# A change to a kernel

A Trainium2 kernel in raw Bass. Each change is traced through the code before it is run; then its result is given, and at the end why.

## The inputs

The reference program's inputs, by name, type and shape:

~~~text
L0_attn_x: float32 [4, 1024, 256]
L0_attn_Wq: float32 [1024, 256]
L0_attn_Wk: float32 [1024, 256]
L0_attn_Wv: float32 [1024, 256]
L0_attn_Wout: float32 [256, 1024]
L0_attn_betas: float32 [1, 16, 1, 64]
L0_ffn_w_gate: float32 [704, 256]
L0_ffn_w_up: float32 [704, 256]
L0_ffn_w_down: float32 [256, 704]
L0_c: float32 [4, 256]
L0_wmod: float32 [256, 1536]
L1_attn_W_q: float32 [256, 256]
L1_attn_b_q: float32 [256]
L1_attn_W_k: float32 [256, 256]
L1_attn_b_k: float32 [256]
L1_attn_W_v: float32 [256, 256]
L1_attn_b_v: float32 [256]
L1_attn_W_o: float32 [256, 256]
L1_attn_b_o: float32 [256]
L1_ffn_w_gate: float32 [704, 256]
L1_ffn_w_up: float32 [704, 256]
L1_ffn_w_down: float32 [256, 704]
L1_c: float32 [4, 256]
L1_wmod: float32 [256, 1536]
~~~

## The kernel

This version passes the check below. Parts that the changes do not touch are left out, as marked.

~~~python
import concourse.bass as bass
from concourse import mybir
from contextlib import ExitStack
import numpy as np
f32 = mybir.dt.float32
bf16 = mybir.dt.bfloat16
i32 = mybir.dt.int32
f32r = mybir.dt.float32r
ALU = mybir.AluOpType
ACT = mybir.ActivationFunctionType
AXX = mybir.AxisListType.X
D = 256
# ... lines 13 to 15 left out
NS = T // 128
NT = NS * NB
NH = 16
FF = 704
# ... lines 20 to 29 left out
EXACT = float(np.float32((1 / 6 / SIXTH) ** 2))
class Count:
    def __init__(self):
        self.n = 0
    def up(self, by=1):
        self.n += by
        return by
class Turns:
    def __init__(self, banks):
        self.banks, self.n, self.freed, self.of = banks, 0, {}, {}
    def take(self, key, sem, value):
        at = self.n % len(self.banks)
        self.n += 1
        self.of[key] = self.banks[at], self.freed.get(at)
        self.freed[at] = (sem, value)
class Banks:
    def __init__(self, banks):
        self.banks, self.n, self.freed, self.of = list(banks), 0, {}, {}
        self.last = {b: b - len(self.banks) for b in self.banks}
    def take(self, key, sem, value, among=None):
        at = min(among or self.banks, key=lambda b: self.last[b])
        self.last[at] = self.n
        self.n += 1
        self.of[key] = at, self.freed.get(at)
        self.freed[at] = (sem, value)
class Shared:
    pass
def by_block(a):
    return a.rearrange("p (b k) -> p b k", k=16)
def spread(a, blocks):
    return a.unsqueeze(2).to_broadcast([128, blocks, 16])
def build(nc, A, out):
    top = ExitStack()
    with top:
        def alloc(ctx, name, shape, dt=f32):
            return ctx.enter_context(nc.sbuf_tensor(name, shape, dt))
        made = {}
        def sem(name):
            if name not in made:
                made[name] = top.enter_context(nc.semaphore(name))
            return made[name]
        g = Shared()
        g.nc, g.A, g.alloc, g.sem, g.top = nc, A, alloc, sem, top
# ... lines 73 to 142 left out
NIT = NS * 2
def slots(it):
    return [(it // 2) * NB + 2 * (it % 2) + half for half in range(2)]
def gate_attended(g, dve, it, ps, to):
    dve.wait_ge(g.sem("a_product"), it + 1)
    for half, slot in enumerate(slots(it)):
        dve.tensor_tensor(to[:, half, :], ps[half][:, 0:D], g.MODR[:, 0, slot % NB, :], ALU.mult).then_inc(g.sem("a_y_gated"), 1)
# ... lines 150 to 157 left out
def segment_attention(g, W):
# ... lines 159 to 164 left out
    with ExitStack() as ctx:
# ... lines 166 to 203 left out
        NAT, WT = PW[:, 0:768], PW[:, 768:2 * 768]
# ... lines 205 to 208 left out
        ROWS = [MP[0:NB, :, :].rearrange("p h v -> p (h v)"), PW[0:NB, 0:6 * D]]
# ... lines 210 to 214 left out
        s_modr = g.sem("modr_in")
        s_x = [g.sem(f"x_in{n}") for n in range(4)]
        s_w = {w: g.sem(f"a_w{w}_in") for w in "vkqo"}
        s_ce, s_silu, s_col, s_colc, s_row, s_rows = (g.sem("mod_" + n) for n in ("exp", "silu", "col", "col_read", "row", "rows_ready"))
        s_vst = [g.sem(f"a_v_stored{n}") for n in range(2)]
        w_in, w_out = g.sem("fw_in"), g.sem("fw_out")
        w_v, w_s, w_t, w_q, w_x, w_c = (g.sem("fw_" + n) for n in ("scaled", "steps", "magnitude", "quantized", "turned", "copied"))
        s_pk, s_pq, s_ts, s_qk, s_tr, s_mm, s_xt, s_qs, s_sl, s_dm, s_pv, s_bt, s_am, s_y = (
            g.sem("a_" + n) for n in ("keys", "queries", "sk_turned", "scores", "p_turned", "new_mem", "x_turned", "q_sums",
                                      "selected", "z_spread", "values", "attended", "mem_read", "product"))
        s_pke, s_pkc, s_pqc, s_pqe, s_tsc, s_mmc, s_ht, s_pvc, s_ex, s_ptc, s_oc, s_gce = (
            g.sem("a_" + n) for n in ("keys_exp", "keys_copied", "queries_copied", "queries_exp", "sk_copied", "new_copied", "h_ready",
                                      "values_copied", "exp", "pt_copied", "att_copied", "gates_exp"))
        s_pks, s_pqs, s_mx, s_rc, s_xn, s_rk, s_mp, s_rf, s_rp, s_sq, s_yt, s_init, s_gr3 = (
            g.sem("a_" + n) for n in ("sk_ready", "sq_ready", "maxima", "sums", "x_normed", "gate_z", "mp_ready", "q_sums_read",
# ... lines 230 to 238 stand in the diff
            return [w for w in work_at.get(step, []) if (it + 1 < NIT or w[0] != "pv") and (piece(it) is not None or w[0] != "wt") and (it == 0 or w[0] != "row")]
        def turns_of_piece(m, half):
            layer, n, h = PIECES_FF[m]
            w = piece_width(h)
            if n < 2:
                return [(a * 128, min(128, w - t * 128), t * D + k * 128, 128) for a, (t, k) in enumerate(((t, k) for t in ((0, 1), (2,))[half] for k in range(KT)))]
            return [(a * 128, 128, t * w + k * 128, min(128, w - k * 128)) for a, (k, t) in enumerate(((k, t) for k in ((0, 1), (2,))[half] for t in range(2)))]
        turns = Banks(range(6))
# ... lines 247 to 253 stand in the diff
                    turns.take(("y", it - 1, half), s_yt, it * 2 - 1 + half)
            else:
                for n in range(4):
                    turns.take(("pv", -1, n), s_pvc, n + 1)
                for n in range(2):
                    turns.take(("row", 0, n), s_rows, 1)
            for n in range(4):
                turns.take(("ts", it, n), s_tsc, it * 4 + n + 1)
            for n in range(4):
                turns.take(("pq", it, n), s_pqs, it * 4 + n + 1, range(2) if n < 2 else range(2, 6))
# ... lines 264 to 269 stand in the diff
                    done = {"mm": (s_mmc, it * 4 + n + 1), "qs": (s_rf, it + 1), "pv": (s_pvc, it * 4 + n + 5),
                            "sl": (s_sq, it * 4 + n + 1), "mp": (s_mp, it * 2 + n + 1), "wt": (w_c, 2 * (piece(it) or 0) + n + 1), "row": (s_rows, 2)}[kind]
                    turns.take((kind, it, n), *done, range(2, 6))
                if step in (-1, 1, 3, 5):
                    q = (step + 1) // 2
                    for half in range(2):
                        turns.take(("qk", it, 2 * q + half), s_ex, it * 8 + 2 * q + 2, [half])
        turns.take(("xq", 0, 0), g.sem("f_xq_copied"), 1)
        def bank(kind, it, n):
            return g.banks[turns.of[kind, it, n][0]]
        done = SKT[:, :, :].rearrange("p h q -> p (h q)"), SK[:, :, :, :].rearrange("p h a v -> p (h a v)")
        ahead = first_rows(g, 0, done[1], done[0][:, 0:2 * D], SW[:, 0:4 * XB], bank("xq", 0, 0))
        xs = A["x"].rearrange("(b s p) d -> s p b d", b=NB, p=128)
        def x_of(s):
            return s if s < 2 else 2 if s < 4 else 3
        def by_chunk(t, n):
            return t[:, :, :].rearrange("p h (t c) -> p h t c", c=16)[:, :, :, 4 * n:4 * n + 4]
        with nc.Block() as block:
            @block.sync
            def _(sp):
# ... lines 290 to 324 left out
                for it in range(NIT):
# ... lines 326 to 361 left out
                for n in range(2):
                    sp.wait_ge(s_vst[n], 32 * NIT)
                for part in range(1, 4):
                    load_modulation(g, sp, 0, part)
                for n, s_used in enumerate((s_pk, s_pq)):
                    sp.wait_ge(s_used, 4 * NIT)
# ... lines 368 to 370 left out
            def _(pe):
                def take(kind, it, n):
                    at, freed = turns.of[kind, it, n]
                    if freed:
                        pe.wait_ge(*freed)
                    return g.banks[at]
# ... lines 377 to 383 left out
                def project(w, kind, it, n, signal):
                    ps = take(kind, it, n)
                    view = ps[:, :].rearrange("p (h t c) -> p c h t", h=NH, c=4) if w == "k" else ps[:, :].rearrange("p (h c t) -> p c h t", h=NH, c=4)
                    for ci in range(4):
                        c = 4 * n + ci
                        for half in range(2):
                            for k in range(KT):
                                mm = pe.matmul(view[64 * half:64 * half + 64, ci, :, :], W[w][:, k, c * DK:(c + 1) * DK], HT[:, k, half, :],
                                               start=(k == 0), stop=(k == KT - 1))
                    mm.then_inc(signal, 1)
                def project_rows(it, n):
                    ps = take("pv", it, n)
# ... lines 396 to 400 left out
                def scores(it, q):
# ... lines 402 to 405 left out
                    for hh in range(4):
                        for half in range(2):
                            sl = slice(64 * half, 64 * half + 64)
                            mm = pe.matmul(ps[half][:, hh * 128:(hh + 1) * 128], QT[sl, 4 * q + hh, :], KTR[sl, 4 * q + hh, :], start=True, stop=True)
                    mm.then_inc(s_qk, 1)
                def products(it, lo=0, hi=16):
                    ps = [take("y", it, half) for half in range(2)] if it + 1 < NIT else g.banks[6:8]
                    pe.wait_ge(s_oc, it * 4 + 4)
                    for c in range(lo, hi):
                        for half in range(2):
                            sl = slice(64 * half, 64 * half + 64)
                            mm = pe.matmul(ps[half][:, 0:D], ATT[sl, c, :], WO[sl, c, :], start=(c == 0), stop=(c == 15))
# ... lines 418 to 421 left out
                    pe.wait_ge(s_silu, 1)
                    pe.wait_ge(s_wma, 32)
                    for n in range(4):
                        for k in range(KT):
                            mm = pe.matmul(ps[:, n * NB:(n + 1) * NB], WM[0][k][:, n * 128:(n + 1) * 128], SILU[:, 0, k, :], start=(k == 0), stop=(k == KT - 1))
                    mm.then_inc(s_col, 1)
                def modulation_rows(n):
                    ps = take("row", 0, n)
                    layer, c0 = (0, 2 * D + n * 512) if n < 2 else (1, (n - 2) * 512)
                    for k in range(KT):
                        mm = pe.matmul(ps[0:NB, :], SILU[:, layer, k, :], WM[layer][k][:, c0:c0 + 512], start=(k == 0), stop=(k == KT - 1))
                    mm.then_inc(s_row, 1)
                modulation_columns()
                pe.wait_ge(s_id, 16)
                turn_x(-1)
# ... lines 437 to 443 stand in the diff
                        products(it - 1)
                    else:
                        pe.wait_ge(s_wl, 1)
                        for n in range(4):
                            project_rows(-1, n)
                        pe.wait_ge(s_wmb, 64)
                        for n in range(2):
                            modulation_rows(n)
                    pe.wait_ge(s_pks, it * 4 + 4)
                    for gr in range(4):
                        ps = take("ts", it, gr)
                        for hh in range(4):
                            mm = pe.transpose(ps[:, hh * 128:(hh + 1) * 128], SKT[:, 4 * gr + hh, :], IDENT[:, :])
                        mm.then_inc(s_ts, 1)
                    if it == 0:
                        pe.wait_ge(s_w["q"], 16)
                    for n in range(4):
                        project("q", "pq", it, n, s_pq)
                    if it == 0:
                        pe.wait_ge(s_const, 80)
                        pe.wait_ge(s_selc, 1)
                        pe.wait_ge(s_init, 1)
# ... lines 466 to 471 stand in the diff
                            pe.wait_ge(s_nr, it * 8 + gr + 1)
                            for n in range(4):
                                mm = pe.transpose(ps[:, n * 128:(n + 1) * 128], EX[:, gr % NEX, n, :], IDENT[:, :])
                            mm.then_inc(s_tr, 1)
                        for kind, n in between(it, step):
                            if kind == "mm":
                                ps = take(kind, it, n)
                                pe.wait_ge(s_tsc, it * 4 + n + 1)
                                pe.wait_ge(s_vin, 32 * (it + 1))
                                for hh in range(4):
                                    h = 4 * n + hh
                                    for half in range(2):
                                        mm = pe.matmul(ps[64 * half:64 * half + 64, hh * 65:(hh + 1) * 65], SK[:, h, half, :], V[:, h, half, :], start=True, stop=True)
                                mm.then_inc(s_mm, 1)
                            elif kind == "qs":
# ... lines 487 to 492 left out
                            elif kind == "pv":
                                project_rows(it, n)
                            elif kind == "row":
                                modulation_rows(n)
                            elif kind == "sl":
# ... lines 498 to 502 left out
                            elif kind == "wt":
# ... lines 504 to 508 left out
                            elif kind == "mp":
# ... lines 510 to 529 left out
                        if step >= 6 and step % 2 == 0:
# ... lines 531 to 534 left out
                            for hh in range(4):
                                for half in range(2):
                                    h, sl = 4 * q + hh, slice(64 * half, 64 * half + 64)
                                    mm = pe.matmul(ps[sl, hh * 128:(hh + 1) * 128], MP[sl, h, :], SQ[sl, h, :], start=False, stop=True, skip_group_check=True)
                            mm.then_inc(s_am, 1)
                products(NIT - 1, 0, 12)
                take("xq", 0, 0)
                ahead.turn(pe, 0)
                products(NIT - 1, 12, 16)
            @block.scalar
            def _(act):
                def columns(it):
# ... lines 547 to 555 left out
                    done.then_inc(s_ht, 1)
                    act.wait_ge(s_ht, it + 2)
                    act.activation(HP[0][:, :, :, :], HT[:, :, :, :], ACT.Copy).then_inc(s_hh, 1)
                def stage(it, n):
                    use = 2 * (it + 1) + n // 2
                    act.wait_ge(s_pv, it * 4 + n + 5)
                    if use:
                        act.wait_ge(s_vst[n % 2], 16 * use)
                    act.activation(VN[:, n % 2, :], bank("pv", it, n)[:, :], ACT.Copy).then_inc(s_pvc, 1)
# ... lines 565 to 570 left out
                def copy_piece(m, half, ps):
# ... lines 572 to 576 left out
                    if n < 2 and half == 0:
                        to, src = WT[:, :].rearrange("p (k t c) -> p t k c", k=KT, t=3)[:, 0:2], ps[:, :].rearrange("p (t k c) -> p t k c", t=2, k=KT)
                    elif n < 2:
                        to, src = WT[:, :].rearrange("p (k c) -> p k c", k=KT)[:, :, 256:256 + w], ps[:, 0:256].rearrange("p (k c) -> p k c", k=KT)[:, :, 0:w]
                    elif half == 0:
                        to, src = WT[:, 0:512], ps[:, :]
                    else:
                        to, src = WT[0:w, 512:768], ps[0:w, 0:256]
                    act.activation(to, src, ACT.Copy, scale=EXACT).then_inc(w_c, 1)
# ... lines 586 to 602 left out
                for it in range(NIT):
                    for n in range(4):
                        src = bank("pk", it, n)[:, :].rearrange("p (h t c) -> p h t c", h=NH, c=4)
                        act.wait_ge(s_pk, it * 4 + n + 1)
                        act.activation(by_chunk(SKT, n), src, ACT.Exp).then_inc(s_pke, 1)
                        act.activation(by_chunk(KTR, n), src, ACT.Copy).then_inc(s_pkc, 1)
                    if it == 0:
                        for n in range(4):
                            stage(-1, n)
# ... lines 612 to 616 left out
                    for n in range(4):
                        src = bank("pq", it, n)[:, :].rearrange("p (h c) -> p h c", h=NH)
                        act.wait_ge(s_pq, it * 4 + n + 1)
                        act.activation(SQ[:, :, 32 * n:32 * n + 32], src, ACT.Exp).then_inc(s_pqe, 1)
                        if n == 0 and it:
                            act.wait_ge(s_y, it)
                        act.activation(QT[:, :, 32 * n:32 * n + 32], src, ACT.Copy, scale=SEG_SCALE).then_inc(s_pqc, 1)
                    if it + 1 < NIT:
                        columns(it)
                    for step in range(-1, 13):
                        if 0 <= step < 8:
                            for hh in range(2):
                                for half in range(2):
                                    n, col = 2 * half + hh, 2 * (step % 2) + hh
                                    if n == 0 and step % 2 == 0:
                                        act.wait_ge(s_mx, it * 4 + step // 2 + 1)
# ... lines 633 to 638 stand in the diff
                            if it * 8 + gr >= 2:
                                act.wait_ge(s_bt, it * 8 + gr - 1)
                            act.activation(PT[:, gr % 2, :, :].rearrange("p n q -> p (n q)"), bank("tr", it, gr)[:, :], ACT.Copy).then_inc(s_ptc, 1)
                        if it == NIT - 1 and step == 8:
                            ahead.normalize(act, 0)
                        if step >= 6 and step % 2 == 0:
                            q = (step - 6) // 2
                            act.wait_ge(s_am, it * 4 + q + 1)
                            act.activation(ATT[:, :, 32 * q:32 * q + 32].rearrange("p c (h t) -> p h c t", t=8),
                                           g.banks[6 + q % 2][:, :].rearrange("p (h c t) -> p h c t", h=4, t=8), ACT.Copy).then_inc(s_oc, 1)
                        for kind, n in between(it, step):
                            if kind == "mm":
                                act.wait_ge(s_mm, it * 4 + n + 1)
# ... lines 652 to 658 stand in the diff
                        if it == NIT - 1 and step == 11:
                            ahead.magnitude(act, 0)
                ahead.copy(act, 0)
            @block.vector
            def _(dve):
                def normalize(it):
                    for half, slot in enumerate(slots(it)):
                        done = dve.tensor_scalar(XN[:, half, :], X[:, slot, :], MV[:, slot, 0:1], RS[:, slot:slot + 1], ALU.subtract, ALU.mult)
                    done.then_inc(s_xn, 1)
                def rows_low(it):
                    dve.wait_ge(s_hh, it + 2)
                    if it >= 0:
                        dve.wait_ge(s_pv, it * 4 + 4)
                    dve.tensor_tensor(HP[1][:, :, :, :], HT[:, :, :, :], HP[0][:, :, :, :], ALU.subtract).then_inc(s_hl, 1)
                def invert_memory(it):
                    dve.wait_ge(s_mmc, it * 4 + 4)
# ... lines 675 to 710 left out
                def signed_least(to, ps):
# ... lines 712 to 718 left out
                    return dve.scalar_tensor_tensor(to, G2, -1.0, G1, ALU.add, ALU.mult)
                def modulation_rows(layer):
                    first = 2 * layer
                    dve.wait_ge(s_row, 2 + 3 * layer)
                    for part in range(2 - first, 6):
# ... lines 724 to 726 left out
                        to = ROWS[layer][:, (part + first - 2) * D:(part + first - 1) * D]
                        if part in (2, 5):
                            done = signed_least(to, ps)
                            if part == 2:
                                done.then_inc(g.dves, g.dve.up())
                        else:
                            dve.tensor_scalar(to, ps, float(part in (1, 4)), None, ALU.add)
# ... lines 734 to 760 left out
                for it in range(NIT):
                    for n in range(4):
                        src = bank("pk", it, n)[:, :].rearrange("p (h t c) -> p h t c", h=NH, c=4)
# ... lines 764 to 768 left out
                        dve.scalar_tensor_tensor(sk, src, 0.0, sk, ALU.max, ALU.add).then_inc(s_pks, 1)
# ... lines 770 to 780 left out
                    if it == NIT - 1:
# ... lines 782 to 790 left out
                    if it + 1 < NIT:
                        rows_low(it)
                    for step in range(-1, 13):
                        if 1 <= step < 9:
                            gr = step - 1
                            dve.wait_ge(s_ex, it * 8 + gr + 1)
                            dve.tensor_reduce(SM[:, 4 * gr:4 * gr + 4], EX[:, gr % NEX, :, :], AXX, ALU.add).then_inc(g.dves, g.dve.up())
                            dve.wait_ge(g.dves, g.dve.n)
                            if it:
                                dve.wait_ge(s_nr, it * 8 - 8 + gr + 1)
                            dve.reciprocal(RC[:, 4 * gr:4 * gr + 4], SM[:, 4 * gr:4 * gr + 4]).then_inc(s_rc, 1)
                        if step in (0, 2, 4, 6):
                            q = step // 2
                            at = turns.of["qk", it, 2 * q][0]
                            dve.wait_ge(s_qk, it * 4 + q + 1)
                            dve.tensor_reduce(MX[:, 8 * q:8 * q + 8].rearrange("p (a h) -> p a h", a=2),
                                              g.PSUM[:, at:at + 2, :].rearrange("p a (h k) -> p a h k", k=128), AXX, ALU.max, negate=True).then_inc(s_mx, 1)
                        if step == 1:
                            invert_memory(it)
                            invert_sums(it, bank("qs", it, 0))
                        if step == 2:
# ... lines 812 to 818 stand in the diff
                            ps = bank(kind, it, n)
                            if kind == "sl":
                                dve.wait_ge(s_sl, it * 4 + n + 1)
                                dve.tensor_tensor(SQ[:, 4 * n:4 * n + 4, :], SQ[:, 4 * n:4 * n + 4, :], ps[:, :].rearrange("p (h q) -> p h q", h=4), ALU.mult).then_inc(s_sq, 1)
                            elif kind == "mp":
                                dve.wait_ge(s_dm, it * 2 + n + 1)
                                if it:
                                    dve.wait_ge(s_am, it * 4)
                                elif n == 0:
                                    dve.wait_ge(s_rst, 32)
                                dve.tensor_tensor(MP[:, 8 * n:8 * n + 8, :], ps[:, :].rearrange("p (h v) -> p h v", v=DK), MEM[:, it % 2, 8 * n:8 * n + 8, 0:DK], ALU.mult).then_inc(s_mp, 1)
                        if it == NIT - 1 and step == 9:
                            dve.wait_ge(s_modr, 16 * 4 + 16 * 2 * NB)
                            ahead.modulate(dve, 0)
                        if it == NIT - 1 and step == 11:
                            ahead.round(dve, 0)
# ... lines 835 to 838 left out
            def _(pool):
# ... lines 840 to 856 left out
                for it in range(NIT):
# ... lines 858 to 895 left out
def over_scale(dve, to, src, blocks, small):
    return dve.tensor_tensor(by_block(to), by_block(src), spread(small[:, blocks:2 * blocks], blocks), ALU.mult)
def steps_of(g, dve, to, mag, v):
    dve.scalar_tensor_tensor(to, mag, LEAST, v, ALU.max, ALU.add).then_inc(g.dves, g.dve.up())
    dve.wait_ge(g.dves, g.dve.n)
    return dve.scalar_tensor_tensor(to, mag, LEAST, to, ALU.max, ALU.subtract)
# ... lines 902 to 910 left out
    at = tiles_of(P)
# ... lines 912 to 978 left out
class OutTiles:
# ... lines 980 to 994 left out
    def project(self, pe, t):
        pe.wait_ge(self.o_at, t + 1)
        for k in range(KT):
            mm = pe.matmul(self.product(t), self.AT[:, t % 2, k, :], self.g.WOG[:, t // NS, k, :], start=(k == 0), stop=(k == KT - 1))
        mm.then_inc(self.o_p, 1)
# ... lines 1000 to 1022 left out
def feed_forward(g, layer, out=None):
    nc, A, X, MV, RS, IDENT, MODR, PSUM = g.nc, g.A, g.X, g.MV, g.RS, g.IDENT, g.MODR, g.PSUM
    lo, hi = layer * NPAIR, layer * NPAIR + NPAIR
    with ExitStack() as ctx:
# ... lines 1027 to 1049 left out
        s_ht, s_si, s_xc, s_hc = (sem(n) for n in ("h_magnitude", "silu", "xq_copied", "hq_copied"))
# ... lines 1051 to 1059 left out
        with nc.Block() as block:
# ... lines 1061 to 1078 left out
            def _(pe):
# ... lines 1080 to 1132 left out
                for P in range(lo, hi + 1):
                    t = out_tile(P)
                    if P < hi:
# ... lines 1136 to 1139 left out
                        if t is not None:
                            attended.project(pe, t)
# ... lines 1142 to 1155 left out
            def _(act):
# ... lines 1157 to 1161 left out
                def magnitude_h(P):
# ... lines 1163 to 1165 left out
                    act.activation(th, hh, ACT.Abs, scale=MAGIC).then_inc(s_ht, 1)
# ... lines 1167 to 1173 left out
                def magnitude_tile(P, e):
                    sl = slice(e * FF, (e + 1) * FF)
# ... lines 1176 to 1178 left out
                    act.activation(th[:, sl], hh[:, sl], ACT.Abs, scale=MAGIC).then_inc(s_ht, 1)
# ... lines 1180 to 1189 left out
                for P in range(lo, hi + 1):
# ... lines 1191 to 1201 left out
                    elif P - 1 != split:
# ... lines 1203 to 1225 left out
            def _(dve):
# ... lines 1227 to 1236 left out
                def round_h(P):
                    dve.wait_ge(s_ht, P + 1 + more)
# ... lines 1239 to 1241 left out
                def scale_tile(P, e):
                    sl = hh[:, e * FF:(e + 1) * FF]
                    dve.wait_ge(s_h, 2 * P + e + 1)
                    scale_of(g, dve, sl, HB, SH[:, 2 * HB * e:2 * HB * (e + 1)], (s_hq, P + more) if e == 0 else None)
                    over_scale(dve, sl, sl, HB, SH[:, 2 * HB * e:2 * HB * (e + 1)]).then_inc(s_hv, 1)
                def round_tile(P, e):
                    sl = slice(e * FF, (e + 1) * FF)
                    dve.wait_ge(s_ht, P + e + 1 + more)
                    if e == 0:
                        dve.wait_ge(s_hq, P + more)
                    steps_of(g, dve, ah[:, sl], th[:, sl], hh[:, sl]).then_inc(s_hs, 1)
# ... lines 1253 to 1343 left out
GROUPS = NB * NG
QCH = 512
# ... lines 1346 to 1351 left out
        at, out = 0, []
# ... lines 1353 to 1377 left out
def split_high(g, act):
    act.wait_ge(g.w_in, 80)
    for to, w in ((g.WQP, g.C1["WQK"]), (g.WVP, g.C1["WV1"])):
        act.activation(to[0][:, :, :], w[:, :, :], ACT.Copy).then_inc(g.sem("b_w_high"), 1)
def split_low(g, dve, n):
    to, w = ((g.WQP, g.C1["WQK"]), (g.WVP, g.C1["WV1"]))[n]
    dve.wait_ge(g.w_in, 80)
    dve.wait_ge(g.sem("b_w_high"), n + 2)
    dve.tensor_tensor(to[1][:, :, :], w[:, :, :], to[0][:, :, :], ALU.subtract).then_inc(g.sem("b_w_low"), 1)
class ProjectionRows:
    def __init__(self, g, XN, HF, bank):
        self.g, self.XN, self.HF, self.bank = g, XN, HF, bank
        self.s_xn, self.s_xt, self.s_hr, self.s_ht, self.s_hl, self.s_pv = (g.sem("b_" + n) for n in ("x_normed", "x_turned", "h_rest", "h_high", "h_low", "values"))
# ... lines 1391 to 1399 left out
    def turn(self, pe, hs, take=None):
# ... lines 1401 to 1407 left out
    def high(self, act, hs):
        g, b = self.g, hs // 2
        for k in range(KT):
# ... lines 1411 to 1413 left out
            act.activation(g.HT[hs % 2][0][:, k, :], self.bank(hs, k)[:, :], ACT.Identity, bias=g.MODC[1][:, 0, k, b:b + 1], scale=g.MODC[1][:, 1, k, b:b + 1]).then_inc(self.s_ht, 1)
    def rest(self, act, hs):
        g, b = self.g, hs // 2
        if hs:
            act.wait_ge(self.s_hl, NIT + hs * 2)
        for k in range(KT):
            act.wait_ge(self.s_ht, NIT + hs * 2 + k + 1)
# ... lines 1421 to 1442 left out
def causal_projections(g, VA, parts):
    nc = g.nc
    BQK, COS, SIN = (g.C1[n] for n in ("BQK", "COS", "SIN"))
    WQP, WVP = g.WQP, g.WVP
    with ExitStack() as tmp:
# ... lines 1448 to 1452 left out
        s_p, s_pv = (g.sem("b_" + n) for n in ("projected", "values"))
# ... lines 1454 to 1464 left out
        turns = Banks(range(8))
        turns.freed[0], turns.last[0] = (g.sem("f_y_added"), NPAIR + 1), 0
        for n in range(NP):
            hs = n // 4
            among = range(4) if n >= LAST_UNITS else range(6) if n >= MAX_FROM - 1 else None
            for ab in range(formed(n)):
                turns.take(("p", n, ab), s_t, turned(n) + (ab + 1 if formed(n) == 2 else 3), among)
            if n % 4 == 0 and hs + 1 < 2 * NB:
                for k in range(KT):
                    turns.take(("ht", hs + 1, k), s_hl, NIT + (hs + 1) * 2 + k + 1, among)
            for place in range(3 if n % 4 == 3 else 1):
                if place:
                    turns.take(("v", hs, place - 1), s_v, hs * 2 + place, among)
                for u in first_units(n, place):
                    for a in range(2):
                        turns.take(("mx", u, a), g.sem("c_maxima"), u + 1, [2 * first_pair(u) + a])
# ... lines 1481 to 1483 left out
        def bank(*key):
            return g.banks[turns.of[key][0]]
        rows = causal_rows(g, HF, lambda hs, k: bank("ht", hs, k))
        with nc.Block(no_gpsimd_drain=True) as block:
# ... lines 1488 to 1500 left out
            def _(pe):
                def take(*key):
                    at, freed = turns.of[key]
                    if freed:
                        pe.wait_ge(*freed)
                    return g.banks[at]
# ... lines 1507 to 1515 left out
                for n in range(NP):
                    hs = n // 4
                    j, w, mt = PIECES[n % 8]
                    if n % 4 == 0:
                        pe.wait_ge(s_hl, NIT + hs * 2 + 2)
# ... lines 1521 to 1561 left out
            def _(dve):
# ... lines 1563 to 1565 left out
                for n in range(NP):
# ... lines 1567 to 1577 left out
                    else:
                        for half in range(2):
                            at, to = slice(64 * half, 64 * half + 64), slice(64 - 64 * half, 128 - 64 * half)
                            dve.scalar_tensor_tensor(TB[to, n % 2, :], bank("p", n, 0)[at, :], BQK[at, col:col + 1], SIN[at, cols], ALU.add, ALU.mult).then_inc(s_t, 1)
# ... lines 1582 to 1630 left out
NST = len(STEPS)
# ... lines 1632 to 1642 left out
MAX_FROM, LAST_UNITS = 17, 8 * NB - 4
# ... lines 1644 to 1650 left out
class CausalMaxima:
# ... lines 1652 to 1656 left out
    def scores(self, pe, gr, u, ps):
# ... lines 1658 to 1662 left out
        if t < 4:
            for a in range(2):
                for b, c0, h, k0, width in places(t, heads):
                    sl = slice(64 * (h % 2), 64 * (h % 2) + 64)
                    mm = pe.matmul(ps[:, b, c0 + width - 128:c0 + width], self.g.IDH[sl, a, :], self.g.MUH[sl, a, :], start=False, stop=True, skip_group_check=True)
        mm.then_inc(self.s_ms, 1)
    def take(self, dve, gr, u, ps):
        t, heads = UNITS[u]
        to = self.g.MXP[:, gr % 2, heads[0]:heads[-1] + 1, t]
        if u == 0 and gr >= 2:
            dve.wait_ge(self.g.sem("c_max_turned"), gr - 1)
        dve.wait_ge(self.s_ms, self.count[gr, u])
        if t >= 4:
            flat = ps.rearrange("p b k -> p (b k)")[:, 0:(t + 1) * 128]
            dve.tensor_tensor_reduce(flat, flat, self.g.MASK[:, T - (t + 1) * 128:T], -1.0, 3e38, ALU.add, ALU.min, to).then_inc(self.s_mx, 1)
        elif t >= 2:
            dve.tensor_reduce(to, ps[:, :, 0:(t + 1) * 128], AXX, ALU.max, negate=True).then_inc(self.s_mx, 1)
        else:
            dve.tensor_reduce(to.rearrange("p (s b) -> p b s", b=2), ps[:, :, 0:(t + 1) * 256].rearrange("p b (s k) -> p b s k", s=2), AXX, ALU.max, negate=True).then_inc(self.s_mx, 1)
# ... lines 1682 to 1690 left out
    for gr in range(GROUPS + 1):
        for at, (n, i) in enumerate(banks):
            items = plan.setdefault((gr, n, i) if gr < GROUPS else (GROUPS, 0, 0), [])
            if gr == 0 and at in CATCH_UP:
                items.append(("max", 1, later[AHEAD + CATCH_UP.index(at)]))
            for word in FOLLOW.get(at, "").split():
                kind, by = KINDS[word[0]]
                if 0 <= gr + by < GROUPS:
                    items.append((kind, gr + by, int(word[1:])))
    plan[2, 0, 0].insert(0, ("bias", 0, 0))
    units = [(0, u) for u in range(NU)] + [(gr, u) for items in plan.values() for kind, gr, u in items if kind == "max"]
    assert len(units) == len(set(units)) == GROUPS * NU
    return plan, {unit: n + 1 for n, unit in enumerate(units)}
OUT_FROM = (GROUPS - 2) * NST + NST // 2 - 2
OUT_EARLY = (NB - 1) * NS
def out_tiles(at):
    if not OUT_FROM <= at < GROUPS * NST - 2:
        return range(0)
# ... lines 1709 to 1717 stand in the diff
            if held and (kind == "attend" or taken > 1):
                to += [("projected", 0, t) for t in held]
# ... lines 1720 to 1728 stand in the diff
FIRST_ROWS, SECOND_NORMS = (1 + min(at for at in range(GROUPS * NST) if b * NS + NS - 1 in out_tiles(at)) for b in range(2))
def causal_core(g, VA, AO, parts):
    nc, A, IDENT, PSUM, X, MODR = g.nc, g.A, g.IDENT, g.PSUM, g.X, g.MODR
    plan, count = core_plan()
    plan = with_tiles(plan)
    rows = nc.dram_tensor("max_rows", [2, G * T], f32, kind="Internal").ap()
    with ExitStack() as tmp:
        def alloc(name, shape, dt=f32):
            return g.alloc(tmp, name, shape, dt)
        NM = alloc("NM1", [32, 2, 128], f32r)
        OS = [alloc("OS", [128, QCH]), g.XQT[:, 1, :, :, :].rearrange("p k a n -> p (k a n)")]
        RD = alloc("RD", [128, 4, G])
        AT = alloc("AT", [128, 2, KT, 128])
        VB = [alloc(f"VB{n}", [128, NS, G, 32]) for n in range(2)]
        PT = [t[:, :].rearrange("p (h c) -> p h c", h=G) for t in (g.R[1], g.RAW, g.TURN)]
        g.ST["k"].append(alloc("kS3", [128, 2, T], f32r))
        ST = g.ST
        MXP = g.MXP
# ... lines 1747 to 1764 left out
        turns = Turns(range(2))
        for items in plan.values():
            for kind, gr, n in items:
                if kind == "turn":
                    turns.take(("mt", gr), s_nl, gr + 1)
                elif kind == "max":
                    turns.take(("mx", gr, n), s_mx, count[gr, n])
                elif kind == "out":
                    turns.take(("ot", 2 * gr + n), s_oa, 2 * gr + n + 1)
                elif kind == "bias":
                    turns.take(("bias",), o_bc, 1)
                elif kind == "turned":
                    turns.take(("out", n), o_x, n + 1)
        turns.take(("xq",), g.sem("f_xq_copied"), NPAIR + 1)
        def pair(*key):
            at = turns.of[key][0]
# ... lines 1781 to 1785 left out
        with nc.Block(no_gpsimd_drain=True) as block:
# ... lines 1787 to 1807 left out
            def _(pe):
                def take(*key):
                    freed = turns.of[key][1]
                    if freed:
                        pe.wait_ge(*freed)
                    return pair(*key)
# ... lines 1814 to 1817 left out
                def attend(at):
                    gr, (j, kt) = at // NST, STEPS[at % NST]
                    N = width_of(j, kt)
# ... lines 1821 to 1838 left out
                def follow(key):
                    for kind, gr, n in plan[key]:
                        if kind == "max":
                            maxima.scores(pe, gr, n, take("mx", gr, n))
                        elif kind == "turn":
                            turn_maxima(gr)
                        elif kind == "out":
                            turn_out(2 * gr + n)
                        elif kind == "bias":
# ... lines 1848 to 1852 left out
                        elif kind == "turned":
                            take("out", n)
                            attended.turn(pe, n)
                        elif kind == "projected":
                            if n == 0:
                                pe.wait_ge(o_wg, 2 * NB)
                            attended.project(pe, n)
# ... lines 1860 to 1862 left out
                for gr in range(GROUPS):
                    pe.wait_ge(s_nr, 32 * (gr + 1))
                    for n in range(NST):
                        j, kt = STEPS[n]
                        qs, N = max(kt * 128, QCH * j), width_of(j, kt)
                        for i, heads in enumerate(score_units(n)):
# ... lines 1869 to 1871 left out
                            for m, h in enumerate(heads):
                                mm = pe.matmul(SB[u % 3][:, m * N:(m + 1) * N], part("k", gr, h, KP + 2, slice(kt * 128, (kt + 1) * 128)), part("q", gr, h, KP + 2, slice(qs, qs + N)), start=True, stop=True)
# ... lines 1874 to 1876 left out
                take("xq")
                rows_first.turn(pe, NPAIR)
            @block.scalar
            def _(act):
                def copy_out(c):
                    act.wait_ge(s_pv, (c // 2) * NST + (4, NST)[c % 2])
                    if c >= 2:
                        act.wait_ge(s_ot, c - 1)
                    act.activation(OS[c % 2][:, :], o_bank[:, :], ACT.Copy).then_inc(s_os, 1)
                def follow(key):
                    for kind, gr, n in plan[key]:
                        if kind == "bias":
                            act.wait_ge(o_bp, 1)
                            act.activation(AT[:, 1, :, :].rearrange("p k n -> p (k n)"), pair("bias")[:, 0, 0:D], ACT.Copy).then_inc(o_bc, 1)
                        if kind == "turned":
                            attended.copy(act, n)
# ... lines 1893 to 1902 stand in the diff
                    for i, heads in enumerate(score_units(at % NST)):
                        u = at // NST * NSU + BEFORE[at % NST] + i
                        act.wait_ge(s_s, u + 1)
                        if at >= 3 and i == 0:
                            act.wait_ge(s_pv, at - 2)
                        act.activation(PT[at % 3][:, heads[0]:heads[-1] + 1:2, 0:N], SB[u % 3][:, 0:len(heads) * N].rearrange("p (a n) -> p a n", n=N), ACT.Exp, scale=CAUSAL_SCALE).then_inc(s_e, 1)
                        follow((at // NST, at % NST, i))
                follow((GROUPS, 0, 0))
                rows_first.copy(act, NPAIR)
            @block.vector
            def _(dve):
                def max_row(gr):
                    ps = pair("mt", gr)
                    dve.wait_ge(s_mt, gr + 1)
                    if gr:
                        dve.wait_ge(s_nw, 16 * gr)
# ... lines 1919 to 1930 left out
                                      RD[:, :, :].unsqueeze(3).to_broadcast([128, 4, G, DH]), ALU.mult).then_inc(s_oa, 1)
                for items in plan.values():
                    for kind, gr, n in items:
                        if kind == "max":
                            maxima.take(dve, gr, n, pair("mx", gr, n))
                        elif kind == "turn":
                            max_row(gr)
                        elif kind == "out":
                            normalize(2 * gr + n)
                        elif kind == "projected":
                            if n == 0:
                                dve.wait_ge(o_bx, NS)
                            attended.add(dve, n)
                        elif kind == "attend":
                            if gr * NST + n == FIRST_ROWS:
# ... lines 1946 to 1955 stand in the diff
            def _(pool):
                def copy_v(gr):
                    if gr >= 2:
                        pool.wait_ge(s_pv, NST * (gr - 1))
                    pool.tensor_copy(VB[gr % 2][:, :, :, 0:DH + 1], VA[:, gr // NG, :, (gr % NG) * G:(gr % NG + 1) * G, :]).then_inc(s_vb, 1)
                def max_rows(gr):
                    pool.wait_ge(s_nw, 16 * (gr + 1))
                    for half in range(2):
                        pool.dma_start(ST["q"][gr % 4][64 * half + KP:64 * half + KP + 2, :, :], rows.rearrange("a (s p q) -> p a s q", s=2, p=2)[half]).then_inc(s_nr, 16)
                for n in range(3):
                    pool.wait_ge(g.sem(f"b_stored{n}"), 16 * len(range(n, 8 * NB, 3)))
                max_rows(0)
                for n in range(2):
                    pool.memset(VB[n][:, :, :, :], 0.0).then_inc(g.pools, g.pool.up())
                pool.wait_ge(g.pools, g.pool.n)
# ... lines 1971 to 2055 left out
~~~

## The check

Each version is built for the chip and then run in the instruction-level simulator with its race detector on. The run must end, and the outputs must be finite and agree with the reference within bounds. A version can fail by a data race, a semaphore race, a deadlock, NaN or inf, wrong values, a read of memory that it has not written, or a refusal by the build. The simulator fills memory that was never written with NaN and refuses most reads of bytes that still belong to an earlier tile.

## Change 1, to the kernel above

~~~diff
--- before.py
+++ after.py
@@ -230,9 +230,12 @@
                                       "parts_ready", "sq_divided", "y_gated", "cleared", "gates_ready"))
         s_wh, s_wl, s_hh, s_hl = (g.sem("b_" + n) for n in ("w_high", "w_low", "h_high", "h_low"))
         s_vg, s_nr, s_dg, s_mem, s_r, s_selc = (g.sem("a_" + n) for n in ("v_gated", "weights", "z_diag", "mem_added", "x_added", "sel_copied"))
-        work_at = {-1: [("mm", 0), ("mm", 1)], 0: [("mm", 2), ("mm", 3), ("pv", 0)], 1: [("qs", 0), ("pv", 1)], 2: [("pv", 2)], 3: [("sl", 0), ("sl", 1)],
-                   4: [("mp", 0), ("mp", 1)], 5: [("sl", 2), ("sl", 3)], 6: [("pv", 3)],
+        work_at = {-1: [("mm", 0), ("mm", 1)], 0: [("mm", 2), ("mm", 3), ("qs", 0), ("pv", 0)], 1: [("pv", 1)], 2: [("pv", 2)], 3: [("pv", 3), ("sl", 0), ("sl", 1)],
+                   4: [("mp", 0), ("mp", 1)], 5: [("sl", 2), ("sl", 3)],
                    7: [("wt", 0)], 8: [("wt", 1)], 9: [("row", 2)], 10: [("row", 3)], 11: [("row", 4)]}
+        keys_at = {7: (0, range(2, 6)), 9: (1, range(2, 6)), 10: (2, range(2))}
+        def keys_ahead(it):
+            return len(keys_at) if it >= 2 else 0
         def piece(it):
             return it - FIRST_FF if 0 <= it - FIRST_FF < len(PIECES_FF) else None
         def between(it, step):
@@ -247,7 +250,7 @@
         turns.take(("col", -1, 0), s_colc, 1)
         turns.take(("ht", -1, 0), s_ht, 1)
         for it in range(NIT):
-            for n in range(4):
+            for n in range(keys_ahead(it), 4):
                 turns.take(("pk", it, n), s_pks, it * 4 + n + 1)
             if it:
                 for half in range(2):
@@ -264,6 +267,9 @@
             if it + 1 < NIT:
                 turns.take(("ht", it, 0), s_ht, it + 2, range(2, 6))
             for step in range(-1, 13):
+                if step in keys_at and it + 1 < NIT and keys_ahead(it + 1):
+                    n, among = keys_at[step]
+                    turns.take(("pk", it + 1, n), s_pks, (it + 1) * 4 + n + 1, among)
                 if step >= 2 and step < 10:
                     turns.take(("tr", it, step - 2), s_ptc, it * 8 + step - 1, range(2, 6))
                 for kind, n in between(it, step):
@@ -437,7 +443,7 @@
                 pe.wait_ge(s_w["k"], 16)
                 for it in range(NIT):
                     pe.wait_ge(s_ht, it + 1)
-                    for n in range(4):
+                    for n in range(keys_ahead(it), 4):
                         project("k", "pk", it, n, s_pk)
                     if it:
                         pe.wait_ge(s_w["o"], 32)
@@ -466,6 +472,9 @@
                     if it + 1 < NIT:
                         turn_x(it)
                     for step in range(-1, 13):
+                        if step in keys_at and it + 1 < NIT and keys_ahead(it + 1):
+                            pe.wait_ge(s_ht, it + 2)
+                            project("k", "pk", it + 1, keys_at[step][0], s_pk)
                         if 2 <= step < 10:
                             gr = step - 2
                             ps = take("tr", it, gr)
@@ -633,6 +642,8 @@
                                     done = act.activation(EX[:, step % NEX, n, :], bank("qk", it, step // 2 * 2 + half)[:, col * 128:(col + 1) * 128], ACT.Exp,
                                                           bias=MX[:, 8 * (step // 2) + 4 * half + col:8 * (step // 2) + 4 * half + col + 1])
                             done.then_inc(s_ex, 1)
+                        if step == 1 and it + 1 < NIT:
+                            stage(it, 0)
                         if 2 <= step < 10:
                             gr = step - 2
                             act.wait_ge(s_tr, it * 8 + gr + 1)
@@ -652,7 +663,7 @@
                                 if n == 0 and it:
                                     act.wait_ge(s_mem, it)
                                 act.activation(NEW[:, 4 * n:4 * n + 4, :].rearrange("p h v -> p (h v)"), bank(kind, it, n)[:, 0:4 * 65], ACT.Copy).then_inc(s_mmc, 1)
-                            elif kind == "pv":
+                            elif kind == "pv" and n:
                                 stage(it, n)
                             elif kind == "wt":
                                 copy_piece(piece(it), n, bank(kind, it, n))
@@ -812,7 +823,7 @@
                             split_sums(it)
                         if step == 7 and it:
                             measure_attended(g, dve, it - 1)
-                        if step == 5 and it + 2 < NIT:
+                        if step == 9 and it + 2 < NIT:
                             dve.wait_ge(s_xt, it + 2)
                             normalize(it + 2)
                         for kind, n in between(it, step):
@@ -1709,9 +1720,13 @@
     steps = GROUPS * NST - 2 - OUT_FROM
     return range((at - OUT_FROM) * OUT_EARLY // steps, (at - OUT_FROM + 1) * OUT_EARLY // steps)
 def with_tiles(plan):
-    held, taken, whole = [], 0, {}
+    held, taken, since, whole = [], 0, 0, {}
     for key, items in plan.items():
         to = whole[key] = []
+        since += 1
+        if held and since == 2:
+            to += [("projected", 0, t) for t in held]
+            held = []
         for item in items:
             kind, gr, n = item
             taken += kind != "attend"
@@ -1720,9 +1735,9 @@
                 held, taken = [], 0
             to.append(item)
             if kind == "attend":
-                held, taken = list(out_tiles(gr * NST + n)), 0
+                held = list(out_tiles(gr * NST + n))
+                taken, since = len(held) - 1, 0
                 assert len(held) <= 2
-                taken = len(held) - 1
                 to += [("turned", 0, t) for t in held]
     assert not held
     return whole
@@ -1893,10 +1908,10 @@
                         if kind == "attend":
                             if closes(gr * NST + n) is not None:
                                 copy_out(closes(gr * NST + n))
-                            if gr * NST + n == FIRST_ROWS + 1:
+                            if gr * NST + n == FIRST_ROWS + 2:
                                 act.wait_ge(s_vb, GROUPS)
                                 rows_first.normalize(act, NPAIR)
-                            if gr * NST + n == FIRST_ROWS + 3:
+                            if gr * NST + n == FIRST_ROWS + 4:
                                 rows_first.magnitude(act, NPAIR)
                 for at in range(GROUPS * NST):
                     N = width_of(*STEPS[at % NST])
@@ -1946,10 +1961,10 @@
                                 norms(g, dve, of_batches(0, 1))
                             if gr * NST + n == SECOND_NORMS:
                                 norms(g, dve, of_batches(1, 2))
-                            if gr * NST + n == FIRST_ROWS + 2:
+                            if gr * NST + n == FIRST_ROWS + 3:
                                 dve.wait_ge(g.sem("modr_in"), 16 * 8 + 16 * 2 * NB)
                                 rows_first.modulate(dve, NPAIR)
-                            if gr * NST + n == FIRST_ROWS + 4:
+                            if gr * NST + n == FIRST_ROWS + 5:
                                 rows_first.round(dve, NPAIR)
                 dve.wait_ge(g.dves, g.dve.n)
             @block.gpsimd
~~~

### Trace

1. Hunks in diff order.
   - `work_at`: `("qs", 0)` moves from step 1 to step 0, and `("pv", 3)` from step 6 to step 3. New `keys_at` and `keys_ahead`.
   - Turns: the head loop for "pk" starts at `keys_ahead(it)`. New takes of `("pk", it + 1, n)` come at steps 7 and 9 among banks 2 to 5, and at step 10 among banks 0 and 1.
   - PE: the head loop is shortened; `project("k", "pk", it + 1, ...)` is added inside the steps, behind a wait on `s_ht`.
   - ACT: `stage(it, 0)` moves to step 1, after the exponentials; `between` skips n = 0.
   - DVE: `normalize(it + 2)` moves from step 5 to step 9.
   - `with_tiles`: a `since` counter flushes "projected" items.
   - FIRST_ROWS offsets on ACT and DVE each grow by one.

2. `stage` order. PE issues pv 0 at step 0, pv 1 at step 1, pv 2 at step 2 and pv 3 at step 3. ACT now runs `stage(it, 0)` at step 1 before its `between` of step 1, which holds pv 1. The order 0, 1, 2, 3 is kept, so the `s_pvc` value `it * 4 + n + 5` still names the right copy. The guard `it + 1 < NIT` equals the filter in `between`. Every PE "pv" wait still has its ACT copy, so this closes.

3. Which trips project keys ahead? `keys_ahead(it + 1)` is 3 when it + 1 >= 2, so the new branch runs for it = 1 up to NIT - 2. In trip it = 0 nothing is taken early. Trips 0 and 1 take all four "pk" turns at their head; trip 2 takes only n = 3 there. Each key is taken exactly once, and `bank("pk", it, n)` finds an entry on ACT and DVE. The `x_of` helper distinguishes s below 4 and beyond, so NS exceeds 2 and NIT exceeds 4; it = 1 is a trip with early keys.

4. Are the operands of an early projection ready? `pe.wait_ge(s_ht, it + 2)` waits for `columns(it)`, which ACT runs before its step loop. W["k"] was waited for before the loop. The next overwrite of HT is `columns(it + 1)`, in the following trip and after that trip's queries in ACT order. Operands close.

5. How long does an early "pk" bank stay held? Its release is `s_pks, (it + 1) * 4 + n + 1`. The only printed increment is on DVE at the head of a trip: `dve.scalar_tensor_tensor(sk, src, 0.0, sk, ALU.max, ALU.add).then_inc(s_pks, 1)`. For it = 1, n = 0 the value is 9. Trips 0 and 1 give 8 in all, so 9 needs the head of trip 2.

6. Is that bank taken again in trip 1? `Banks.take` chooses `min(among or self.banks, key=lambda b: self.last[b])`, the least recently taken bank. All takes in steps 7 to 9 are among `range(2, 6)`, four banks; "qk" turns come only at steps -1, 1, 3 and 5. "row" is filtered out for it > 0. A bank just taken is therefore taken again on the fourth take after it. Order from step 7, calling the least recent bank a, then b, c, d:
   - without a "wt" piece: pk(2, 0) takes a; tr 5 takes b; step 8 tr 6 takes c; step 9 pk(2, 1) takes d; tr 7 takes a.
   - with a "wt" piece: pk(2, 0) takes a; tr 5 takes b; wt 0 takes c; step 8 tr 6 takes d; wt 1 takes a.
   In both cases a is taken again inside trip 1, and the recorded release is (s_pks, 9).

7. What does PE do there? `take` runs `pe.wait_ge(*freed)`, so before tr 7 (or wt 1) PE waits for s_pks >= 9. The following PE instructions are behind that wait in PE's stream.

8. Can s_pks reach 9 while PE stands there? Could DVE run ahead into trip 2? Its reductions need only `s_ex` and `s_qk`, and the scores for those exponentials were issued earlier, so DVE may leave trip 1's steps. At the head of trip 2, though, its operation adds onto `sk`, the exponential that ACT writes with `act.activation(by_chunk(SKT, n), src, ACT.Exp).then_inc(s_pke, 1)`. The DVE wait itself is in lines 764 to 768, left out; the data dependence requires ACT's write first.
   - ACT reaches that line only after its trip 1 step loop.
   - At step 9 of that loop ACT runs `act.wait_ge(s_tr, it * 8 + gr + 1)`, which is 16 for gr = 7. That increment comes from the tr 7 transposes, behind PE's wait.
   - In the "wt" case ACT is stopped at step 8 in `copy_piece`, which consumes what PE has not produced, and in any case at s_tr 16.
   So PE waits for DVE, DVE for ACT, ACT for PE. The architecture page of the Trainium skill says each engine has its own instruction stream and they synchronize only through semaphores; no stream can overtake its own wait here.

9. Could another increment rescue s_pks? The only printed producer is the DVE line. The early pk(2, 2) take, among banks 0 and 1, is not reached. Reading the release as an earlier count does not help, since 8 is the total before trip 2. The cycle stands.

10. Remaining places.
   - "qs" at step 0: its operand lines 487 to 492 are left out. DVE still waits in `invert_sums` at step 1, after PE's issue, so the order is consistent.
   - `normalize(it + 2)` at step 9 waits on `s_xt` it + 2, signalled by `turn_x(it)` ahead of the steps. This closes.
   - `with_tiles`: `held` is flushed either by an item or by the second key, and `since` resets on each attend. ACT and DVE read the same plan as PE, so "projected" orders agree. The FIRST_ROWS offsets keep normalize, modulate, magnitude, round in the order 2, 3, 4, 5. All of this lies after the attention segment.

11. Forecast. The bank reuse in step 6 follows from four banks and least-recent choice, on every schedule, in the first trip that projects keys ahead. No earlier fault was found in the printed lines: trip 0 runs without early keys, and the changed order of stages is consistent. The kernel is expected to stop in trip 1 with PE waiting for s_pks 9.

Verdict before the run: it deadlocks (chance of passing: 4 in 100).

### Result

The version deadlocked.

~~~text
DeadlockException: Deadlock detected!
simulate(): machine quiescent with 13 timeline(s) still parked — deadlock:
  Core 0: ACT waits for PE, PE waits for DVE, DVE waits for ACT.
  Core 0: ACT is stuck at I-8875 (EventSemaphore, just before kernel.py:652): a_p_turned (Sem140) is 15 and must be >= 16. PE I-1444 (Matmult, kernel.py:483) would add 1, but comes 4 instructions after I-1440, where PE is stuck; 112 more instructions would add to it.
  Core 0: PE is stuck at I-1440 (EventSemaphore, just before kernel.py:483): a_sk_ready (Sem162) is 8 and must be >= 9. DVE I-11239 (TensorScalarPtr, kernel.py:780) would add 1, but comes 2 instructions after I-11236, where DVE is stuck; 55 more instructions wou
~~~

## Trying a fix

Step 8 found this cycle. PE, just before line 483, needs a_sk_ready 9 and has 8; ACT needs a_p_turned 16 and has 15. Repair: take early key banks only after step 9's transposes and every "wt" take; excluding held banks would leave those takes only three.

~~~diff
--- before.py
+++ after.py
@@ -234,5 +234,5 @@
                    4: [("mp", 0), ("mp", 1)], 5: [("sl", 2), ("sl", 3)],
                    7: [("wt", 0)], 8: [("wt", 1)], 9: [("row", 2)], 10: [("row", 3)], 11: [("row", 4)]}
-        keys_at = {7: (0, range(2, 6)), 9: (1, range(2, 6)), 10: (2, range(2))}
+        keys_at = {10: (0, range(2, 6)), 11: (1, range(2, 6)), 12: (2, range(2))}
         def keys_ahead(it):
             return len(keys_at) if it >= 2 else 0
~~~

For trips that project ahead, steps 10 to 12 contain no other bank take, so no wait for the next head's s_pks remains inside them. Banks 2 to 5 again serve all transposes and pieces; the next head starts with a rotation close to the original. Three projections still run ahead in order. The risk is a fault that the deadlock hid: the denser "wt" rotation in later trips, or the untested "projected" and FIRST_ROWS changes. Those orders look consistent. Chance of passing: 77 in 100.

The patched version passed the check.

The pass confirms that moving the early keys past the step 9 transposes and the pieces cures the cycle; the patched version was not run on a chip. The try says "only three": after the step 9 key, tr 7 would have two, and without a piece it could use tr 5's bank, so that count alone does not rule exclusion out. The repair gives up projecting keys between the last transposes and pieces.

## Why change 1 failed

The rule comes from the code. `Banks.take` picks the least recently taken bank and records its release; PE's `take` then waits for that release, whichever trip raises it.

In the passing kernel the same `min(...)` was safe: "pk" was taken at the head of its own trip, where it is also consumed.

A chip would hang too, since the cycle is in the instruction streams; the Trainium skill's hang page lists unsatisfiable semaphore waits as a cause.

The trace in hindsight. Steps 6 and 8 decided it. Step 6 holds, and so does the cycle of step 8: the bank choice returns the first early key's bank to a take inside the same trip, and the release depends on engines that wait for PE.

The result settles the open branch of step 6: PE is stuck just before the transposes, so trip 1 has no "wt" piece; otherwise wt 1 at step 8 would have blocked first. For that "wt" case step 8 names a false place: ACT would stop before `copy_piece`, at `act.wait_ge(s_am, it * 4 + q + 1)`, because PE issues the step 8 matmuls that raise `s_am` only after its `between` loop. The branch was not taken, and the verdict does not rest on it. Step 8 left DVE's wait (lines 764 to 768) unseen; the message confirms that DVE waits for ACT. Step 10 leaned on the left-out lines 487 to 492 for "qs"; that move stands in the patched version too, as do the `with_tiles` and FIRST_ROWS changes.

To carry over. When a bank is taken earlier for work whose release comes only in the next trip, run the bank choice by hand from that take up to the point where the release is raised. Check that no later take lands on it while its release depends on engines that wait for the taker.
